# Order and timing of the accumulations, scratch stores and output turns of the seventh outer product in the closing Strassen phase

A Trainium2 kernel in Tile, reviewed for correctness before it was run.

## The reference

~~~python
import numpy as np
import jax
import jax.numpy as jnp
def _softmax(x, axis=-1):
    return jax.nn.softmax(x, axis=axis)
def _gelu(x):
    return jax.nn.gelu(x, approximate=True)
def _silu(x):
    return jax.nn.silu(x)
def _sigmoid(x):
    return jax.nn.sigmoid(x)
def _layernorm(x, axis=-1, eps=1e-05):
    m = jnp.mean(x, axis=axis, keepdims=True)
    v = jnp.var(x, axis=axis, keepdims=True)
    return (x - m) / jnp.sqrt(v + eps)
def _scatter_add(tgt, idx, src, axis=0):
    return tgt.at[idx].add(src)
def _segment_sum(src, seg, n):
    return jax.ops.segment_sum(src, seg, n)
kernel_name = 'mk_prb_d1_jaxref_r4_306c30'
def setup_inputs(seed: int=0):
    np.random.seed(seed)
    _w = jnp.asarray
    def _L0_attn_setup():
        import jax, jax.numpy as jnp
        import numpy as np
        import math
        NH, NKV, D = (32, 8, 128)
        def _alibi_slopes(n):
            cp2 = 2 ** math.floor(math.log2(n))
            base = 2.0 ** (-8.0 / cp2)
            slopes = base ** np.arange(1, cp2 + 1, dtype=np.float32)
            if cp2 != n:
                extra_base = 2.0 ** (-4.0 / cp2)
                extra = extra_base ** np.arange(1, 1 + 2 * (n - cp2), 2, dtype=np.float32)
                slopes = np.concatenate([slopes, extra])
            return slopes.astype(np.float32)
        key = jax.random.key(seed)
        k1, k2, k3 = jax.random.split(key, 3)
        B, S, H = (4, 256, 1024)
        qkv_out = NH * D + 2 * NKV * D
        return {'hidden_states': jax.random.normal(k1, (B, S, H), jnp.float32) * 0.02, 'w_qkv': jax.random.normal(k2, (H, qkv_out), jnp.float32) * 0.02, 'w_o': jax.random.normal(k3, (NH * D, H), jnp.float32) * 0.02}
    _L0_attn_in = _L0_attn_setup()
    def _L0_ffn_setup():
        import jax, jax.numpy as jnp
        import numpy as np
        RANKS = (8, 16, 32, 64)
        TOPK = 1
        SCALING = 1.0 / 4
        key = jax.random.key(seed)
        ks = jax.random.split(key, 7)
        D_IN, D_OUT, MAX_R, N_RANKS = (1024, 1024, 64, len(RANKS))
        B_, S_ = (4, 512)
        return {'hidden_states': jax.random.normal(ks[0], (B_, S_, D_IN), jnp.float32), 'W': jax.random.normal(ks[1], (D_OUT, D_IN), jnp.float32) * 0.02, 'b': jax.random.normal(ks[2], (D_OUT,), jnp.float32) * 0.02, 'A': jax.random.normal(ks[3], (MAX_R, D_IN), jnp.float32) * 0.02, 'B': jnp.zeros((D_OUT, MAX_R), jnp.float32) + jax.random.normal(ks[4], (D_OUT, MAX_R), jnp.float32) * 0.02, 'gate_w': jax.random.normal(ks[5], (N_RANKS, D_IN), jnp.float32) * 0.02, 'gate_b': jax.random.normal(ks[6], (N_RANKS,), jnp.float32) * 0.02}
    _L0_ffn_in = _L0_ffn_setup()
    _d = {'L0_attn_hidden_states': _L0_attn_in['hidden_states'], 'L0_attn_w_qkv': _L0_attn_in['w_qkv'], 'L0_attn_w_o': _L0_attn_in['w_o'], 'L0_ffn_W': _L0_ffn_in['W'], 'L0_ffn_b': _L0_ffn_in['b'], 'L0_ffn_A': _L0_ffn_in['A'], 'L0_ffn_B': _L0_ffn_in['B'], 'L0_ffn_gate_w': _L0_ffn_in['gate_w'], 'L0_ffn_gate_b': _L0_ffn_in['gate_b']}
    _x0 = _d['L0_attn_hidden_states']
    _d['L0_attn_hidden_states'] = jax.random.normal(jax.random.fold_in(jax.random.key(seed), 1), (4, 512, 1024), dtype=_x0.dtype)
    del _x0
    return _d
def reference(L0_attn_hidden_states, L0_attn_w_qkv, L0_attn_w_o, L0_ffn_W, L0_ffn_b, L0_ffn_A, L0_ffn_B, L0_ffn_gate_w, L0_ffn_gate_b):
    def _L0_attn_ref(hidden_states, w_qkv, w_o):
        import jax, jax.numpy as jnp
        import numpy as np
        import math
        NH, NKV, D = (32, 8, 128)
        def _alibi_slopes(n):
            cp2 = 2 ** math.floor(math.log2(n))
            base = 2.0 ** (-8.0 / cp2)
            slopes = base ** np.arange(1, cp2 + 1, dtype=np.float32)
            if cp2 != n:
                extra_base = 2.0 ** (-4.0 / cp2)
                extra = extra_base ** np.arange(1, 1 + 2 * (n - cp2), 2, dtype=np.float32)
                slopes = np.concatenate([slopes, extra])
            return slopes.astype(np.float32)
        B, S, H = hidden_states.shape
        G = NH // NKV
        scale = D ** (-0.5)
        qkv = hidden_states @ w_qkv
        q = qkv[..., :NH * D].reshape(B, S, NKV, G, D)
        k = qkv[..., NH * D:NH * D + NKV * D].reshape(B, S, NKV, D)
        v = qkv[..., NH * D + NKV * D:].reshape(B, S, NKV, D)
        scores = jnp.einsum('bqhgd,bkhd->bhgqk', q, k) * scale
        slopes = jnp.asarray(_alibi_slopes(NH)).reshape(NKV, G)
        pos = jnp.arange(S)
        rel = pos[:, None] - pos[None, :]
        sqrt_dist = jnp.sqrt(jnp.maximum(rel, 0).astype(jnp.float32))
        bias = -slopes[:, :, None, None] * sqrt_dist
        bias = jnp.where(rel[None, None] >= 0, bias, -jnp.inf)
        attn = jax.nn.softmax(scores + bias[None], axis=-1)
        out = jnp.einsum('bhgqk,bkhd->bqhgd', attn, v).reshape(B, S, NH * D)
        return out @ w_o
    def _L0_ffn_ref(hidden_states, W, b, A, B, gate_w, gate_b):
        import jax, jax.numpy as jnp
        import numpy as np
        RANKS = (8, 16, 32, 64)
        TOPK = 1
        SCALING = 1.0 / 4
        bsz, seq, d_in = hidden_states.shape
        out = jnp.einsum('bsd,od->bso', hidden_states, W) + b
        x = hidden_states.reshape(-1, d_in)
        scores = x @ gate_w.T + gate_b
        probs = jax.nn.softmax(scores, axis=-1)
        routing_weights, selected = jax.lax.top_k(probs, TOPK)
        routing_weights = routing_weights / jnp.sum(routing_weights, axis=-1, keepdims=True)
        lora_outputs = jnp.stack([x @ A[:r, :].T @ B[:, :r].T for r in RANKS], axis=1)
        sel = jnp.take_along_axis(lora_outputs, selected[:, :, None], axis=1)
        final = jnp.sum(sel * routing_weights[:, :, None], axis=1)
        return out + final.reshape(bsz, seq, -1)
    x = L0_attn_hidden_states
    xn = _layernorm(x, axis=-1)
    x = x + _L0_attn_ref(xn, L0_attn_w_qkv, L0_attn_w_o) + _L0_ffn_ref(xn, L0_ffn_W, L0_ffn_b, L0_ffn_A, L0_ffn_B, L0_ffn_gate_w, L0_ffn_gate_b)
    return x
_drawn_inputs = setup_inputs
def setup_inputs(seed=0):
    import zlib
    import numpy as np
    out = dict(_drawn_inputs(seed))
    spreads = {}
    factors = {'L0_ffn_b': 3.562, 'L0_ffn_gate_b': 25.518}
    for name, (base, spread) in spreads.items():
        noise = np.random.default_rng([zlib.crc32(name.encode()), seed]).standard_normal(out[name].shape)
        drawn = base * np.exp(spread * noise) if base else spread * noise
        out[name] = jnp.asarray(drawn.astype(out[name].dtype))
    for name, factor in factors.items():
        out[name] = (out[name] * factor).astype(out[name].dtype)
    return out
~~~

## The kernel before

This version passed the check below.

Parts that the change does not touch are left out, as marked.

~~~python
from collections import deque
from contextlib import ExitStack
import numpy as np
import concourse.bass as bass
import concourse.tile as tile
from concourse import mybir
from concourse.bass import ds, ts
from concourse.masks import make_identity
from concourse._compat import with_exitstack
F32 = mybir.dt.float32
AF = mybir.ActivationFunctionType
ALU = mybir.AluOpType
AX = mybir.AxisListType
PE = mybir.EngineType.PE
SP = mybir.EngineType.SP
DVE = mybir.EngineType.DVE
POOL = mybir.EngineType.Pool
P = 128
NH, NKV, D = 32, 8, 128
G = NH // NKV
RANKS = (8, 16, 32, 64)
NR = len(RANKS)
RMAX = RANKS[-1]
EPS = 1e-5
FAR = 2.0e37
BIG = 3.4e38
def alibi_slopes():
    base = 2.0 ** (-8.0 / NH)
    return [float(s) for s in base ** np.arange(1, NH + 1, dtype=np.float32)]
OUTER = (1, 2, 6, 5, 3, 7, 4)
PROJECTED = (1, 2, 6, 3, 7, 4, 5)
MIDDLE = (1, 2, 3, 6, 7, 4, 5)
SLOT = {1: 0, 7: 1, 2: 2, 4: 3, 5: 4, 6: 5, 3: 6}
SUMMED = {5: 0, 7: 1, 4: 2, 6: 3}
@with_exitstack
def kernel_body(
# ... lines 37 to 42 left out
    b: bass.AP,
    at: bass.AP,
    bt: bass.AP,
    gate_wt: bass.AP,
    gate_b: bass.AP,
    out: bass.AP,
):
    nc = tc.nc
    B, S, H = x.shape
    DOUT = wt.shape[1]
    NC = H // P
    HC = NC // 2
    NT = S // P
    NP = B // 2
    HS = S // 2
    SCALE = D ** -0.5
    KB = 5
# ... lines 60 to 64 left out
    def pool(name, **kw):
        return tc.tile_pool(name=name, bufs=1, reuse_waits="tile", **kw)
    const = ctx.enter_context(tc.tile_pool(name="const", bufs=1))
    dram = ctx.enter_context(tc.tile_pool(name="scratch", bufs=1, space=bass.MemoryType.DRAM))
    ident = const.tile([P, P], F32, tag="ident", name="ident")
    make_identity(nc, ident)
    eps = const.tile([P, 1], F32, tag="eps", name="eps")
    nc.gpsimd.memset(eps, EPS)
    warm = const.tile([P, 1], F32, tag="warm", name="warm")
    nc.scalar.activation(warm, eps, AF.Sqrt)
    def scratch(name, shape):
        return dram.tile(shape, F32, tag=name, name=name)
# ... lines 77 to 83 left out
    m_d = {i: scratch(f"m{i}", [P, 4, 2 * KB, HS]) for i in OUTER}
    c_d = {
        (n, r, c): scratch(f"c{n}_{r}{c}", [P, 2, NP, HS])
        for n in ("u", "w", "v", "y") for r in range(2) for c in range(2)
    }
    def add(eng, dst, u, v):
        return eng.tensor_tensor(dst, u, v, ALU.add)
    def sub(eng, dst, u, v):
        return eng.tensor_tensor(dst, u, v, ALU.subtract)
    def sums_a(eng, s1, s2, s3, s4, a11, a12, a21, a22):
        add(eng, s1, a21, a22)
        sub(eng, s3, a11, a21)
        sub(eng, s2, s1, a11)
# ... lines 97 to 106 left out
    class Inner:
        def __init__(self, name, bank, tmp, mult, into, base=None, after=None, late=None, begun=None):
            self.__dict__.update(
                name=name, bank=bank, tmp=tmp, mult=mult, into=into, base=base, after=after,
                late=late, begun=begun,
            )
        def read(self, dst, src, row, col):
            if self.base is None:
                nc.scalar.copy(dst, src)
            else:
                add(nc.vector, dst, src, self.base(row, col))
        def last(self, row, col, src, other):
            dst = self.into(row, col)
            add(nc.vector, dst, src, other)
            self.done(row, col)
        def done(self, row, col):
# ... lines 123 to 172 left out
    def rotation(**kinds):
        turn = {k: 0 for k in kinds}
        def bank(kind, name):
            k = kinds[kind][turn[kind] % len(kinds[kind])]
            turn[kind] += 1
            return psum.tile([P, S], F32, tag=f"bank{k}", name=f"p{kind}_{name}")
        return bank
    def normalise(xr, xn, t):
        st = stats.tile([P, 2, 6], F32, tag="bn", name=f"bn_{t}")
# ... lines 182 to 184 left out
        mv = stats.tile([P, 2], F32, tag="mv", name=f"mv_{t}")
        nc.vector.bn_aggr(mv, st)
        rstd = stats.tile([P, 1], F32, tag="rstd", name=f"rstd_{t}")
# ... lines 188 to 190 left out
        off = stats.tile([P, 1], F32, tag="off", name=f"off_{t}")
# ... lines 192 to 204 left out
    def low_rank(bank, t, chunk):
        bi = t // NT
        if t % NT == 0:
            us[bi] = stats.tile([P, NT, RMAX + NR], F32, tag="us", name=f"us_{bi}")
# ... lines 209 to 214 left out
    def route(bi):
        u = us.pop(bi)
        shape = [P, NT, NR]
        def small(tag, n=NR):
            return stats.tile([P, NT, n], F32, tag=tag, name=f"{tag}_{bi}", bufs=1)
        lg, pr, red, inv, top = small("lg"), small("pr"), small("red", 1), small("inv", 1), small("top", 1)
        nc.vector.tensor_tensor(
            lg, u[:, :, RMAX:], gb.unsqueeze(1).to_broadcast(shape), ALU.add
        )
        nc.vector.tensor_reduce(red, lg, AX.X, ALU.max)
# ... lines 225 to 227 left out
        yield
        nc.vector.tensor_reduce(red, pr, AX.X, ALU.add)
        nc.vector.reciprocal(inv, red)
        nc.vector.tensor_tensor(pr, pr, inv.to_broadcast(shape), ALU.mult)
# ... lines 232 to 257 left out
    def masked(bank, bi, u, umT):
        tr = bank("tr", f"u_{bi}")
        for t in range(NT):
            nc.tensor.transpose(tr[:RMAX, ts(t, P)], u[:, t, :RMAX], ident)
        nc.gpsimd.memset(umT[RMAX : RMAX + 1], 1.0)
        nc.scalar.copy(umT[:RMAX], tr[:RMAX])
    def project(attention):
# ... lines 265 to 267 left out
        with pool("a") as sb, tc.tile_pool(name="stats", bufs=2, reuse_waits="tile") as stats:
            ag = stats.tile([P, NC, RMAX + NR], F32, tag="ag", name="ag", bufs=1)
            gb = stats.tile([P, NR], F32, tag="gb", name="gb", bufs=1)
# ... lines 271 to 285 left out
            def buf(tag, name):
                where = ar if tag in ("w0", "x11", "xi1", "x12", "xi2") else sb
                return where.tile([P, *sizes[tag]], F32, tag=tag, name=name, bufs=counts.get(tag, 1))
# ... lines 289 to 303 left out
            NS = len(sets) // NP
# ... lines 305 to 320 left out
            class Pair:
# ... lines 322 to 325 left out
                def home(self, k):
                    i = {11: 1, 12: 2, 22: 4, 21: 7}.get(k, k)
                    self.X[k] = self.XO[i] = buf(PLACES[i], f"x{k}_{self.p}")
                    return self.X[k]
# ... lines 330 to 332 left out
                def put_by(self, i):
# ... lines 334 to 343 left out
                    yield
                def outer(self, k, engs):
                    x = self.X
                    for c in range(HC):
                        e = engs[c]
                        if k == 5:
                            add(e, x[5][:, c], x[21][:, c], x[22][:, c])
                        elif k == 7:
                            sub(e, x[21][:, c], x[11][:, c], x[21][:, c])
# ... lines 353 to 357 left out
                def inner(self, i, eng):
# ... lines 359 to 364 left out
                    self.XI[i] = {m: operand_a(m, a11, a12, a22, s) for m in range(1, 8)}
                    add(eng, s[0], a21, a22)
                    yield
                    sub(eng, s[1], s[0], a11)
# ... lines 369 to 371 left out
                    sub(eng, s[3], a12, s[1])
                    self.ready.add(i)
                    yield
            PLACES = {1: "x11", 2: "x12", 7: "x21", 4: "x22", 5: "xo5", 6: "xo6", 3: "xo3"}
            pairs = [Pair(0), Pair(1)]
            V, GP = nc.vector, nc.gpsimd
            W, TO = {}, {}
# ... lines 379 to 395 left out
            def inner_w(st, i):
# ... lines 397 to 401 left out
                t = [t[:, k] for k in range(4)]
                sums_b(nc.gpsimd, *t, b11, b12, b21, b22)
                return {m: operand_b(m, b11, b21, b22, t) for m in range(1, 8)}
            inner = {}
# ... lines 406 to 411 left out
            def item(st, i, acc):
# ... lines 413 to 415 left out
                XI = pairs[p].XI
                def mult(m, dst, start):
                    for c in range(2):
# ... lines 419 to 421 left out
                        )
                base = None if i in (1, 5) else "u"
                new = {1: "u", 3: "v", 5: "r"}.get(i)
                res = {2: (0, 0), 4: (1, 0)}.get(i)
                if new:
                    acc[new] = r4(f"{new}_{n}")
                dst = r4(f"c_{n}") if res else acc[new or "u"]
                left = [4]
                def store(t, row, col, wait):
                    in_while(wait, lambda: put(t, row, col))
                def put(t, row, col):
# ... lines 433 to 437 left out
                def after(row, col):
                    left[0] -= 1
                    if i == 5:
                        for k, place in (("v", (0, 1)), ("u", (1, 1))):
                            q, r = quarter(acc[k], row, col), quarter(dst, row, col)
                            if left[0]:
                                add(GP, q, q, r)
                            else:
                                in_while(2, lambda q=q, r=r: add(GP, q, q, r))
                                store(acc[k], *place, 14)
                    elif res and left[0] == 0:
                        store(dst, *res, 3)
                b_t = acc.get(base)
                return Inner(
                    n, bank, tmp, mult,
                    lambda row, col: quarter(dst, row, col),
                    (lambda row, col: quarter(b_t, row, col)) if base else None,
                    after,
                )
# ... lines 457 to 460 left out
            OWN = (3, 5, 7, 9, 14, 18, 22, 26)
# ... lines 462 to 493 left out
            def need_w(st, i):
                while i not in TO.get(st, {}):
                    do(weights)
            def need(pair, i):
# ... lines 498 to 533 left out
            def tile_of_second(t):
# ... lines 535 to 563 left out
                yield from pause(4)
                add(V, high, low, high)
                yield
                sub(V, low, xf_t[:, :HC], low)
# ... lines 568 to 584 left out
            def weights_put_by(turn):
# ... lines 586 to 606 left out
                def busy(eng):
                    held = pace[2] > pace[4] if eng is GP else own_sums()
                    return held or taken.get(eng, -9) > pace[2] - 2
                yield from pause(9 * turn)
                for n in range(turn, len(pieces), 3):
# ... lines 612 to 630 left out
                    pin(nc.sync.dma_start(out=dst, in_=w))
                    put_by.add(key)
                    yield from pause(6)
            def once(f, *args):
# ... lines 635 to 639 left out
            def hand_over(a, b, i):
                soon.append(pause(2))
                soon.append(once(b.take, i))
                at = PROJECTED.index(i)
                if at:
                    soon.append(b.inner(PROJECTED[at - 1], V))
                if i == 5:
                    soon.extend([pause(6), b.inner(5, V)])
# ... lines 648 to 650 left out
            def stream():
# ... lines 652 to 656 left out
                bring(4, flat(homes[2])[:, :H])
                nc.sync.dma_start(out=ag[:, :, :RMAX], in_=at.rearrange("(c p) r -> p c r", p=P))
                nc.sync.dma_start(out=ag[:, :, RMAX:], in_=gate_wt.rearrange("(c p) r -> p c r", p=P))
                bring(5, flat(homes[2])[:, H:])
                nc.gpsimd.dma_start(out=gb, in_=gate_b.partition_broadcast(P))
                for t, k in ((6, "xi7"), (7, "xi4")):
                    bring(t, buf(k, f"in_{k}").rearrange("p a b c -> p (a b c)")[:, :H])
# ... lines 664 to 679 left out
                for st in sets[:2]:
# ... lines 681 to 683 left out
                    if st == sets[0]:
# ... lines 685 to 687 left out
                        for k in (5, 6):
                            soon.append(a.outer(k, (V, V, V, V)))
                        soon.append(a.inner(6, V))
                        soon.extend(ranks_of_first(NT + t) for t in range(NT))
                later.extend([pause(9), routing(0), routing(1)])
                for j in (3, 7, 4, 5):
                    if j in (3, 7):
                        soon.append(a.outer(j, (V, V, V, V)))
                    soon.append(a.inner(j, GP if j == 4 else V))
                later.extend(a.put_by(j) for j in OUTER)
# ... lines 698 to 703 left out
                for k, st in enumerate(sets):
# ... lines 705 to 710 left out
                    for i in PROJECTED:
# ... lines 712 to 718 left out
                        pace[3] = k > 0 and k not in (NS - 1, NS)
                        pace[4] = pace[2] + {1: 0, 5: 4}.get(i, 9)
                        if k == len(sets) - 1 and i == 3:
                            done_first.__exit__(None, None, None)
# ... lines 723 to 741 left out
    def attend(front, begin):
        early = pool("bq", side="right")
        with ExitStack() as stack:
# ... lines 745 to 753 left out
            def buf(tag, name):
                where = sq if tag in queries else sb
                return where.tile([P, *sizes[tag]], F32, tag=tag, name=name, bufs=counts.get(tag, 1))
# ... lines 757 to 768 left out
            dist = buf("dist", "dist")
            nc.gpsimd.iota(
                dist, [[-1, S]], base=S - P, channel_multiplier=1,
                allow_small_or_imprecise_dtypes=True,
            )
            nc.vector.tensor_scalar_max(dist, dist, 0.0)
            nc.scalar.activation(dist, dist, AF.Sqrt)
            nc.gpsimd.affine_select(
                out=dist, in_=dist, compare_op=ALU.is_ge, fill=FAR,
                base=S - P, pattern=[[-1, S]], channel_multiplier=1,
            )
            def distances(u):
# ... lines 781 to 792 left out
            def scores(u, i):
# ... lines 794 to 796 left out
                tot = sb.tile([P, G], F32, tag=f"tot{i}", name=f"tot_{m}", bufs=2)
                pr = PR[u, i] = buf(f"p{i}", f"p_{m}")
                for g in range(G):
# ... lines 800 to 803 left out
                    low = sb.tile([P, 1], F32, tag=f"low{g}", name=f"low_{m}_{g}", bufs=2)
                    nc.vector.tensor_tensor_reduce(
                        pr[:, g], sc[:, :n], bias[p, h][:, g, S - n :], -SCALE, BIG,
                        ALU.add, ALU.min, low,
                    )
                    nc.scalar.activation(
# ... lines 810 to 812 left out
                for g in range(G):
                    nc.gpsimd.tensor_scalar(
                        pr[:, g], pr[:, g], tot[:, g : g + 1], 1.0, ALU.mult, ALU.mult
                    )
            PT, OS = {}, {}
# ... lines 818 to 837 left out
            def outer_sums(p, h, tokens=slice(0, S)):
# ... lines 839 to 843 left out
                sums_a(
                    nc.vector if (p, h) == last else nc.gpsimd, t[:, 0], t[:, 1], a[2], t[:, 2], *a
                )
                return o[1], OS[p, h]
            def middle_sums(p, h, which, of, t, kept):
                g = len(which)
                a = t.rearrange("p (g e) (r k) -> p g e r k", g=g, r=2) if of == "o" else t.rearrange(
# ... lines 851 to 853 left out
                n = f"{p}_{h}_{which[0]}"
                m = buf("ot", f"ot_{n}")[:, : (3 + kept) * g].rearrange("p (s g) k -> p s g k", g=g)
                s1, s2, s4 = [m[:, k] for k in range(3)]
                s3 = m[:, 3] if kept else a21
                eng = nc.gpsimd if of == "o" and not kept else nc.vector
                kb, kp = divmod(h + 2, KB)
                queue = nc.gpsimd if (p, h) == last and not kept else nc.sync
                d = [s_d[i][:, :, p, kb, kp] for i in which]
                if kept:
                    for k in range(g):
                        nc.sync.dma_start(out=d[k][:, 0:4:2], in_=a[:, k, :, 0])
                        nc.sync.dma_start(out=d[k][:, 3], in_=a[:, k, 1, 1])
                pin(add(eng, s1, a21, a22))
                yield
                pin(sub(eng, s2, s1, a11))
# ... lines 869 to 872 left out
                for k in range(g):
                    if kept:
                        nc.sync.dma_start(out=d[k][:, 1], in_=s3[:, k])
                    else:
# ... lines 877 to 960 left out
    QUARTERS = [(0, 0), (0, 1), (1, 0), (1, 1)]
    order = [(i, m) for i in OUTER for m in MIDDLE]
    pin = tc.keep_in_program_order
    class Operands:
# ... lines 965 to 970 left out
        def load(self, r, f, near=None):
# ... lines 972 to 974 left out
            t = self.a[r, f] = home.tile([P, KB, HS], F32, tag=tag, name=f"{tag}_{self.n}")
# ... lines 976 to 979 left out
        def load_weights(self):
            i, m = self.i, self.m
            w = self.third.tile([P, 2 * KB, HS], F32, tag="w" + "xyz"[self.n % 3], name=f"w_{self.n}")
# ... lines 983 to 994 left out
        def tokens(self, k):
            a, s = self.a, self.s
            if k != 3:
                home, n = (self.home, 1) if k == 1 else (self.homes[2], 2)
                s[k] = home.tile([P, KB, HS], F32, tag=f"s{k}", name=f"s{k}_{self.n}", bufs=n)
            if k == 1:
                pin(add(nc.vector, s[1], a[1, 0], a[1, 1]))
            elif k == 2:
                pin(sub(nc.vector, s[2], s[1], a[0, 0]))
# ... lines 1004 to 1006 left out
                s[3] = a[1, 0]
                pin(sub(nc.vector, s[3], a[0, 0], a[1, 0]))
        def weights(self, k):
            b, t = self.b, self.t
            home, n = (self.home, 1) if k < 3 else (self.homes[2], 2)
            t[k] = home.tile([P, KB, P], F32, tag=f"t{k}", name=f"t{k}_{self.n}", bufs=n)
            u, v = {
                1: (b[0, 1], b[0, 0]), 2: (b[1, 1], t[1]), 3: (b[1, 1], b[0, 1]),
                4: (b[1, 0], t.get(2)),
            }[k]
            pin(sub(nc.vector if self.n == 1 and k > 2 else nc.gpsimd, t[k], u, v))
        def steps(self, m, bk, start):
            a, b, s, t = self.a, self.b, self.s, self.t
            x = a.get({1: (0, 0), 2: (0, 1), 4: (1, 1)}.get(m))
            if x is None:
                x = s[{3: 4, 5: 1, 6: 2, 7: 3}[m]]
            w = {1: b[0, 0], 2: b[1, 0], 3: b[1, 1]}.get(m)
            if w is None:
                w = t[{4: 4, 5: 1, 6: 2, 7: 3}[m]]
            yield from chunks(bk, w, x, start)
        def plain(self, row, col, bk):
            for f in range(2):
                yield from chunks(bk, self.b[f, col], self.a[row, f], f == 0, f == 1)
    def chunks(bk, w, x, start, stop=True):
        for k in range(KB):
            nc.tensor.matmul(
                bk, w[:, k], x[:, k], start=start and k == 0, stop=stop and k == KB - 1,
                skip_group_check=True,
            )
            yield
    class Plain:
        late = None
        def __init__(self, name, bank, ops, into, base, after, begun):
            self.__dict__.update(
                name=name, bank=bank, ops=ops, into=into, base=base, after=after, begun=begun
            )
        def quarter(self, kind, row, col):
            bk = self.begun.get((row, col))
            if bk is None:
                bk = self.bank(kind, f"{self.name}_{row}{col}")
                for _ in self.ops.plain(row, col, bk):
                    pass
            dst = self.into(row, col)
            if self.base is None:
                nc.scalar.copy(dst, bk)
            else:
                add(nc.vector, dst, bk, self.base(row, col))
            self.after(row, col)
        def m1(self):
            self.quarter("c", 0, 0)
        def m5(self):
            self.quarter("d", 0, 1)
        def m6(self):
            self.quarter("a", 1, 0)
        def m3(self):
            self.quarter("d", 1, 1)
        def m2(self):
            pass
        m7 = m4 = m2
    RANKED = {2: (0, 0), 3: (0, 1), 7: (1, 1), 4: (1, 2)}
    def finish(sb, homes, ops, begun):
        bank_of = rotation(c=(3, 0), d=(2, 4), a=(5, 1), tr=(6, 7))
        def bank(kind, name):
            t = bank_of(kind, name)
            return t if kind == "tr" else t[:, :HS]
        def tmp(tag, name):
            return sb.tile([P, HS], F32, tag=tag, name=f"{tag}_{name}", bufs=2)
        def r4(name, tag="r4"):
            return sb.tile([P, 2, NP, HS], F32, tag=tag, name=name, bufs={"r4": 8, "u": 2}[tag])
        def quarter(t, row, col):
            return t[:, col, row]
        for tags, shape, n in (
            ("x", [NP, 2, HS], 4), ("btb", [DOUT], 1), ("um", [NP, S], 1), ("lw", [12, P], 1),
            ("r4", [2, NP, HS], 8), ("t4", [KB, P], 2), ("u", [2, NP, HS], 2),
            ("m1 m5 m6", [HS], 2), ("wz", [2 * KB, HS], 1), ("sa10z sa11z", [KB, HS], 1),
            ("s2 s4", [KB, HS], 2), ("t3", [KB, P], 2),
        ):
            for tag in tags.split():
                rank = tag in ("btb", "um", "lw")
                sb.tile([RMAX + 1 if rank else P, *shape], F32, tag=tag, name=f"lay_{tag}", bufs=n)
        low = {}
        def of(n):
            if n not in ops:
                ops[n] = Operands(n, homes)
            return ops[n]
        def low_rank(i):
            row, col = RANKED[i]
            if "b" not in low:
                t = low["b"] = sb.tile([RMAX + 1, DOUT], F32, tag="btb", name="btb")
                nc.sync.dma_start(out=t[:RMAX, :], in_=bt)
                nc.sync.dma_start(out=t[RMAX : RMAX + 1, :], in_=b.unsqueeze(0))
            if low.get("row") != row:
                low["row"] = row
                u = low["u"] = sb.tile([RMAX + 1, NP, S], F32, tag="um", name=f"um_{i}")
                for p in range(NP):
                    nc.sync.dma_start(out=u[:, p], in_=um_d[2 * p + row])
            if low.get("col") != col:
                low["col"] = col
                w = low["w"] = sb.tile(
                    [RMAX + 1, 12, P], F32, tag="lw", name=f"lw_{i}"
                )[:, :9].rearrange("p (a b) k -> p a b k", b=3)
                c = [
                    low["b"][:, ts(j, S)].rearrange("p (a b k) -> p a b k", a=2, b=2) for j in range(2)
                ]
                if col == 2:
                    pin(sub(nc.gpsimd, w[:, :2, :2], c[0], c[1]))
                else:
                    nc.scalar.copy(w[:, :2, :2], c[col])
                pin(sub(nc.gpsimd, w[:, 2, :2], w[:, 0, :2], w[:, 1, :2]))
                pin(sub(nc.gpsimd, w[:, :, 2], w[:, :, 0], w[:, :, 1]))
        leaving, stored, now = deque(), [], [0]
        def send():
            for s in [s for s in stored if s[0] <= now[0]]:
                stored.remove(s)
                s[1]()
        def store(dst, src, wait=3):
            stored.append((
                now[0] + wait, lambda: pin(nc.scalar.dma_start(out=dst, in_=src))
            ))
        def rows(t, p, row, col, r, c):
            at = (2 * p + row) * NT + 2 * r
            return t[:, at : at + 2, ds(col * S + c * HS, HS)]
        def leave(t, where, wait=None):
            n = "_".join(str(k) for k in where)
            x_t = sb.tile([P, NP, 2, HS], F32, tag="x", name=f"x_{n}", bufs=4)
            def arrive():
                for p in range(NP):
                    pin(nc.scalar.dma_start(out=x_t[:, p], in_=rows(xf, p, *where)))
            stored.append((now[0], arrive))
            def turn(p):
                tr = bank("tr", f"f_{n}_{p}").rearrange("p (a b k) -> p a b k", a=2, b=2)
                for k in range(2):
                    for j in range(2):
                        nc.tensor.transpose(tr[:, k, j], t[:, j, p, ts(k, P)], ident)
                y = x_t[:, p].rearrange("p a (b k) -> p a b k", b=2)
                pin(add(nc.vector, y, tr, y))
                store(rows(outf, p, *where), x_t[:, p], 1)
            if wait is None:
                return turn
            for p in range(NP):
                leaving.append((now[0] + wait, lambda p=p: turn(p)))
        BASE = {2: "u", 6: "u", 5: "w", 3: "v", 4: "y"}
        KEPT = {1: "u", 6: "w", 5: "v"}
        PLACE = {2: (0, 0), 3: (0, 1), 4: (1, 0)}
        def taken(name, i, r, c):
            t = r4(f"{name}_{i}_{r}{c}")
            pin(nc.sync.dma_start(out=t, in_=c_d[name, r, c]))
            return t
        class Outer:
            def __init__(self, i):
                self.i, self.base, self.t, self.given = i, BASE.get(i), {}, {}
            def prefetch(self, m):
                for at in {2: [(0, 0)], 3: [(0, 1)], 4: [(1, 0)], 7: [(1, 1)]}.get(m, []):
                    if self.base:
                        self.given[at] = taken(self.base, self.i, *at)
                for at in {2: [(0, 0)], 4: [(1, 0)], 5: [(0, 1), (1, 1)]}.get(m, []):
                    if self.i == 7:
                        self.given[at] = [taken(k, 7, *at) for k in "wv"]
            def done(self, at, t):
                i = self.i
                if i in KEPT:
                    store(c_d[(KEPT[i], *at)], t)
                elif i in PLACE:
                    leave(t, (*PLACE[i], *at), 3)
                else:
                    y, v = self.given.pop(at)
                    pin(add(nc.gpsimd, y, y, t))
                    store(c_d[("y", *at)], y)
                    pin(add(nc.gpsimd, v, v, t))
                    leave(v, (1, 1, *at), 7)
        def item(n, outer):
            i, m = order[n]
            name = f"{i}_{m}"
            o = ops[n]
            t = outer.t
            has = outer.base is not None
            base = None
            if m == 1:
                dst = t["u"] = r4(f"u_{i}", "u")
            elif m in (6, 7):
                dst = base = t["u"]
            elif m == 3 and has:
                dst = base = outer.given.pop((0, 1))
            else:
                dst = r4(f"x_{name}")
                if m in (2, 4):
                    base = t["u"]
            t[m] = dst
            left = [4]
            final = n == len(order) - 1
            def after(row, col):
                left[0] -= 1
                if final:
                    if left[0] == 3:
                        u = t["u"]
                        pin(add(nc.gpsimd, u, u, outer.given.pop((1, 1))))
                        turns = [leave(t[3], (*PLACE[i], 0, 1)), leave(u, (*PLACE[i], 1, 1))]
                        for w, p, f in ((3, 0, 0), (4, 0, 1), (4, 1, 0), (4, 1, 1)):
                            leaving.append((now[0] + w, lambda p=p, f=turns[f]: f(p)))
                    q = quarter(dst, row, col)
                    for acc, eng in ((t[3], nc.vector), (t["u"], nc.gpsimd if left[0] else nc.vector)):
                        a = quarter(acc, row, col)
                        pin(add(eng, a, a, q))
                    return
                if left[0]:
                    return
                if m in (2, 4):
                    at = {2: (0, 0), 4: (1, 0)}[m]
                    if has:
                        pin(add(nc.gpsimd, dst, dst, outer.given.pop(at)))
                    outer.done(at, dst)
                elif m == 6:
                    pin(add(nc.gpsimd, t[3], t[3], dst))
                elif m == 5:
                    pin(add(nc.vector, t[3], t[3], dst))
                    outer.done((0, 1), t[3])
                    pin(add(nc.gpsimd, dst, dst, t["u"]))
                    if has:
                        pin(add(nc.gpsimd, dst, dst, outer.given.pop((1, 1))))
                    outer.done((1, 1), dst)
            def into(row, col):
                return quarter(dst, row, col)
            def base_of(row, col):
                return quarter(base, row, col)
            if n == 0:
                return Plain(name, bank, o, into, None, after, begun)
            def mult(l, bk, start):
                if i in RANKED and m in RANKED and l in RANKED:
                    (_, _), (r, c), (p, d) = RANKED[i], RANKED[m], RANKED[l]
                    nc.tensor.matmul(
                        bk, low["w"][:, c, d], low["u"][:, p, ts(r, HS)], start=start, stop=False,
                        skip_group_check=True,
                    )
                    start = False
                for _ in o.steps(l, bk, start):
                    pass
            return Inner(name, bank, tmp, mult, into, base_of if base is not None else None, after)
        def beside(n, slot):
            if n + 1 < len(order):
                nxt = of(n + 1)
                {1: lambda: n and (nxt.tokens(1), nxt.weights(1)), 2: lambda: (nxt.tokens(2), n and nxt.weights(2)),
                 3: lambda: nxt.weights(3), 4: lambda: (nxt.tokens(4), nxt.weights(4)),
                 5: lambda: nxt.tokens(3)}.get(slot, lambda: None)()
            if n + 2 < len(order):
                o = of(n + 2)
                {2: lambda: o.load(1, 0), 3: lambda: (o.load(1, 1), o.load_weights()),
                 4: lambda: o.load(0, 0), 6: lambda: o.load(0, 1)}.get(slot, lambda: None)()
            now[0] += 1
            send()
            if leaving and leaving[0][0] <= now[0]:
                leaving.popleft()[1]()
        outers = {}
        prev = None
        for n, (i, m) in enumerate(order):
            if m == 1:
                outers[i] = Outer(i)
                if i in RANKED:
                    low_rank(i)
            if n + 1 < len(order) and order[n + 1][1] != 1:
                outers[i].prefetch(order[n + 1][1])
            it = item(n, outers[i])
            it.m1()
            beside(n, 1)
            it.m5()
            beside(n, 2)
            if prev is not None:
                prev.m4()
            beside(n, 3)
            for slot, step in ((4, it.m6), (5, it.m3), (6, it.m2), (7, it.m7)):
                step()
                beside(n, slot)
            prev = it
        prev.m4()
        while leaving or stored:
            now[0] += 9
            send()
            if leaving:
                leaving.popleft()[1]()
    psum = ctx.enter_context(pool("psum", space=bass.MemoryType.PSUM))
    homes, begun = [], {}
    ops = {n: None for n in range(2)}
    def lay(home, k):
        for tag, shape in (
            ("w" + k, [2 * KB, HS]), ("sa00", [KB, HS]), ("sa01", [KB, HS]), (f"sa10{k}", [KB, HS]),
            (f"sa11{k}", [KB, HS]), ("s1", [KB, HS]), ("t1", [KB, P]), ("t2", [KB, P]),
        ):
            home.tile([P, *shape], F32, tag=tag, name=f"lay_{tag}_{k}")
    def bring(n, *parts):
        if ops[n] is None:
            ops[n] = Operands(n, homes)
        for rc in parts:
            if rc == "w":
                ops[n].load_weights()
            else:
                ops[n].load(*rc)
    def second_home(o):
        homes.append(ctx.enter_context(pool("c1b", side="right")))
        lay(homes[1], "y")
        ops[0].load(1, 1, o[:, 0, :HS])
        bring(1, (0, 0), (1, 0))
        ops[1].load(1, 1, o[:, 1, :HS])
        bring(1, "w", (0, 1))
    def begin():
        bank = rotation(a=(0,), b=(1,))
        for kind, rc in (("a", (0, 0)), ("b", (0, 1))):
            begun[rc] = bank(kind, "begun")[:, :HS]
            yield from ops[0].plain(*rc, begun[rc])
    with tc.manual_schedule(engines={PE, SP}):
        attention = attend(
            (
                lambda: bring(0, "w", *QUARTERS[:3]), second_home,
                lambda: (ops[1].weights(1), ops[1].weights(2)), lambda: ops[1].tokens(1),
            ),
            begin,
        )
        project(lambda: next(attention))
    with tc.manual_schedule(engines={PE}):
        with pool("c1") as home:
            homes.append(home)
            lay(home, "x")
            next(attention, None)
            with pool("c2") as sb:
                homes.append(sb)
                finish(sb, homes, ops, begun)
def kernel(**inputs):
    import concourse.bacc as _bacc
    import concourse.tile as _tile
    from concourse import mybir as _mybir
    from concourse.bass_utils import run_bass_kernel_spmd as _run
    given = {k: np.asarray(v) for k, v in inputs.items()}
    ordered = [
        ("x", given["L0_attn_hidden_states"]),
        ("w_qkv", given["L0_attn_w_qkv"]),
        ("w_o", given["L0_attn_w_o"]),
        ("wt", given["L0_ffn_W"].T),
        ("b", given["L0_ffn_b"]),
        ("at", given["L0_ffn_A"].T),
        ("bt", given["L0_ffn_B"].T),
        ("gate_wt", given["L0_ffn_gate_w"].T),
        ("gate_b", given["L0_ffn_gate_b"]),
    ]
    nc = _bacc.Bacc("TRN2", target_bir_lowering=False, num_devices=1)
    arrays, args = {}, []
    for name, a in ordered:
        a = np.ascontiguousarray(a)
        arrays[f"in_{name}_dram"] = a
        args.append(
            nc.dram_tensor(f"in_{name}_dram", a.shape, _mybir.dt.from_np(a.dtype), kind="ExternalInput").ap()
        )
    shape = given["L0_attn_hidden_states"].shape
    args.append(
        nc.dram_tensor("out_0_dram", shape, _mybir.dt.from_np(np.dtype("float32")), kind="ExternalOutput").ap()
    )
    with _tile.TileContext(nc) as tc:
        kernel_body(tc, *args)
    r = _run(nc, [arrays], core_ids=[0])
    return r.results[0]["out_0_dram"]
~~~

## The change

For outer product 7, each finished quarter feeds two accumulators: `v`, which becomes a block of the output, and `y`, which goes to DRAM scratch for outer product 4. The change adds into `v` first and lets it leave one tick sooner. The `y` sums collect in a list that a new `keep()` empties once all the `v` sums of the item are issued, and their stores go out one tick later. The GpSimd work that the output transposes wait for should therefore come first.

~~~diff
--- before.py
+++ after.py
@@ -1153,9 +1153,9 @@
             pin(nc.sync.dma_start(out=t, in_=c_d[name, r, c]))
             return t
         class Outer:
             def __init__(self, i):
-                self.i, self.base, self.t, self.given = i, BASE.get(i), {}, {}
+                self.i, self.base, self.t, self.given, self.kept = i, BASE.get(i), {}, {}, []
             def prefetch(self, m):
                 for at in {2: [(0, 0)], 3: [(0, 1)], 4: [(1, 0)], 7: [(1, 1)]}.get(m, []):
                     if self.base:
                         self.given[at] = taken(self.base, self.i, *at)
@@ -1169,12 +1169,16 @@
                 elif i in PLACE:
                     leave(t, (*PLACE[i], *at), 3)
                 else:
                     y, v = self.given.pop(at)
+                    pin(add(nc.gpsimd, v, v, t))
+                    leave(v, (1, 1, *at), 6)
+                    self.kept.append((at, y, t))
+            def keep(self):
+                for at, y, t in self.kept:
                     pin(add(nc.gpsimd, y, y, t))
-                    store(c_d[("y", *at)], y)
-                    pin(add(nc.gpsimd, v, v, t))
-                    leave(v, (1, 1, *at), 7)
+                    store(c_d[("y", *at)], y, 4)
+                self.kept.clear()
         def item(n, outer):
             i, m = order[n]
             name = f"{i}_{m}"
             o = ops[n]
@@ -1214,8 +1218,9 @@
                     at = {2: (0, 0), 4: (1, 0)}[m]
                     if has:
                         pin(add(nc.gpsimd, dst, dst, outer.given.pop(at)))
                     outer.done(at, dst)
+                    outer.keep()
                 elif m == 6:
                     pin(add(nc.gpsimd, t[3], t[3], dst))
                 elif m == 5:
                     pin(add(nc.vector, t[3], t[3], dst))
@@ -1223,8 +1228,9 @@
                     pin(add(nc.gpsimd, dst, dst, t["u"]))
                     if has:
                         pin(add(nc.gpsimd, dst, dst, outer.given.pop((1, 1))))
                     outer.done((1, 1), dst)
+                    outer.keep()
             def into(row, col):
                 return quarter(dst, row, col)
             def base_of(row, col):
                 return quarter(base, row, col)
~~~

## The check

The check is the build for the chip, then a run in the instruction-level simulator with its race detector on. The run must end, and the outputs must be finite and agree with the reference within bounds. The ways it can end:

A. it passes
B. a data race: two accesses to the same memory (SBUF, PSUM or DRAM) that nothing orders, a PSUM bank conflict among them
C. a semaphore race: a wait that different increments can meet, or an increment or clear that is not ordered with a wait and can change what the wait sees
D. deadlock or hang: instructions wait on each other for ever, whether the build finds the cycle, the simulator stops, or the run times out
E. NaN or inf turns up in an output or on the way
F. wrong values: finite, but they differ from the reference by more than the check allows
G. a read of memory that was never written or still holds another tile's data, or an access out of bounds
H. the build refuses the kernel: no space, an operand or instruction that the hardware rules do not allow, or a check of the builder such as low-precision accumulation
I. the chip stops the program with an error

## The review, before the run

Only outer product 7 reaches the changed branch of `done`: `KEPT` holds 1, 6, 5 and `PLACE` holds 2, 3, 4. For every other `i`, `kept` is empty and `keep()` does nothing.

**Scratch `c_d["y", r, c]`, the riskiest place.** The ACT queue writes it through the deferred `store(c_d[("y", *at)], y, 4)`. SP reads it in `taken("y", 4, ...)`. The dependency is tracked only if the store is emitted before the load.
- `beside` advances `now` seven times per item, so at item n, slot s, `now` = 7n+s. Item n finishes in `prev.m4()` of the next trip, at 7(n+1)+2. Part of `Inner` is not shown, but no step of the item comes after `m4`.
- Item 41 (7, m=5) finishes at 296. Its y01 and y11 stores fall due at 300, in `beside(42, 6)`.
- y01 is loaded by `prefetch(3)` at the start of n=43, after tick 301. y11 is loaded at n=45. The closest margin is one tick and it holds.
- y00 is stored at 265 and loaded at n=42. y10 is stored at 293 and loaded at n=46.
- The two DMAs are on different queues. By the Trainium skill's page "DMA: Bandwidth & Descriptors", only the completion semaphore orders them. The scratch tile's read-after-write dependency supplies that wait.

**Slots of `r4`, eight.** The tightest stretch is n=40 to 42.
- n=40: x_7_3, w10, v10, w01, v01, w11, v11 and x_7_4 make 8.
- Tick 289: item 40 finishes. `keep()` runs in the same callback, so x_7_4 still has its last use here.
- x_7_5's first write comes through `into`. The m1, m5 and m6 products have their own temporaries, so this should be at `m3`, tick 291. It takes x_7_4's slot, making 8 again.
- w10 is now stored at 293 instead of 292, still before y00 is loaded at the start of n=42 (tick 294). The live tiles are then x_7_3, v10, w01, v01, w11, v11, x_7_5 and y00, which is 8.
- Tick 296: x_7_3 and x_7_5 die in the same callback. v10 dies at 296 instead of 297.

The count never exceeds 8 in program order, so no first write waits for a release emitted later.

**Slots of `x`, four.** v10's tile arrives at 290 and its stores go out at 296 and 297. The two tiles of item 41 arrive at 297, turn at 302 to 305 and are stored by 306. At most three are live.

**The `leaving` queue.** It is FIFO and pops one entry per tick. Item 36 uses 267 and 268, item 40 uses 295 and 296, and item 41 uses 302 to 305. Item 43's first entry is due at 313. No entry blocks another.

**Values.** `y` and `v` are separate tiles, and neither add writes `t`. In m=5, `t[3]` is final before `done((0, 1), t[3])`, and `dst` receives `t["u"]` and is final before `done((1, 1), dst)`. Nothing modifies either before `keep()`. Each tile gets the same addends in the same order.

**Closures.** `store` binds `dst` and `src` as arguments, so the loop in `keep` has no late-binding fault. `kept` is cleared after each use.

**Queue cycles.** GpSimd now runs v01, `dst += u`, v11, y01, y11. The ACT stores at 300 wait for the last two, and the PE turns at 302 wait for the v sums. All these waits point backward in program order, so no cycle forms.

**PSUM.** The turns still alternate whole banks 6 and 7 through `bank("tr", ...)`, with tracked reuse. Only their place among the matmuls moves by one tick. Shapes, dtypes and SBUF layout are unchanged.

The place that deserves the least trust is the full `r4` ring around n=41 to 42, where w10's release is now one tick before the y00 load.

A 0.90, B 0.01, C 0.01, D 0.04, E 0.005, F 0.015, G 0.01, H 0.005, I 0.005

Forecast: A.

## The result

The version passed the check. It also gave the right result on a Trainium2 chip.

## An earlier try

An earlier version of this change produced NaN or inf:

~~~text
NonfiniteError: cy_01_172 has 131072 nan elements, 100%
~~~

From that version to this one:

~~~diff
--- before.py
+++ after.py
@@ -1170,19 +1170,19 @@
                     leave(t, (*PLACE[i], *at), 3)
                 else:
                     y, v = self.given.pop(at)
                     pin(add(nc.gpsimd, v, v, t))
                     leave(v, (1, 1, *at), 6)
                     self.kept.append((at, y, t))
             def keep(self):
                 for at, y, t in self.kept:
                     pin(add(nc.gpsimd, y, y, t))
-                    store(c_d[("y", *at)], y, 4 * len(self.kept))
+                    store(c_d[("y", *at)], y, 4)
                 self.kept.clear()
         def item(n, outer):
             i, m = order[n]
             name = f"{i}_{m}"
             o = ops[n]
             t = outer.t
             has = outer.base is not None
             base = None
             if m == 1:
~~~

## Which parts matter

Each of these was run through the same check:

- the change without its part at lines 1218 to 1218 (from `elif m == 6:`) of the kernel before: deadlocked ("DeadlockException: Deadlock detected! / Tile v_7_11_18860 (needed by I-18861, InstDMACopy from kernel.py::1153) is waiting for a slot of tag 'r4' of pool 'c2' (bufs=8); all of that tag's slots are held by v_7_01_18856, v_7_10_18775, w_7_00_18411, w_7_01_18854, w_7_10_18773, w_7_11_18858, x_7_2_18518, x_7_3_18603. / If the tiles on a line above must be live at the same time, raise bufs= for their tag or give some of them another tag.")

## Why

**The `y` scratch between outer products 7 and 4.** `store(c_d[("y", *at)], y, 4)` only appends to `stored`. `send()` emits the ACT-queue store once `now` reaches the due tick. The load is emitted by `taken` at the start of a trip. Tile can make the load wait only for a store emitted before it.

- `order` puts (7, m=5) at n=41 and (4, m=1) at n=42. `now` is 7n+s after `beside(n, s)`.
- Item 41 finishes in `prev.m4()` of trip 42, its last step (part of `Inner` is not printed), at tick 294+2 = 296. Its `y` stores fall due at 300 and leave in `beside(42, 6)`.
- `prefetch(3)` loads y01 at the start of n=43, after tick 301. A due tick of 301 would still be in time; 302 would not.

The earlier try decides this place. It had `4 * len(self.kept)`. After m=5 the list holds two entries, so the wait was 8 and the due tick 304, in `beside(43, 3)`. The load of y01 was emitted about three ticks before its store, so it read scratch that had never been written. The error names `cy_01` and 131072 elements at 100%. That is the whole tile: 128 × 2 × 2 × 256, with `NP` = 2 and `HS` = 256.

The other three quarters had room in the earlier try. y00 and y10 came from one-entry lists, so their wait was 4 in both versions. y11, also due at 304, is loaded at n=45, after tick 315.

**The eight `r4` slots.** `kept` keeps `y` and `t` in use until `keep()` runs. In this version the call after `outer.done(at, dst)` empties it in the same callback, so x_7_2 is finished with after m=2 and x_7_4 after m=4. w_7_00 and w_7_10 are finished with once their stores, emitted four ticks later, are done.

The run without that call decides this place too. In code order:
- w_7_00, x_7_2 and x_7_3 are written first.
- w_7_10 and v_7_10 follow, from `prefetch(4)` at n=39.
- `prefetch(5)` at n=40 writes w_7_01, v_7_01, w_7_11 and then v_7_11.
- The only `keep()` left comes last, at the end of m=5.

The first eight of these are exactly the holders the tool lists, and v_7_11 is the ninth. Its load waits for a slot. Neither w_7_00 nor x_7_2 can be freed before the deferred `pin(add(nc.gpsimd, y, y, t))`, and w_7_00 is also read by the store after it. That add is pinned on GpSimd behind `add(nc.gpsimd, v, v, t)`, which reads v_7_11. The wait closes on itself.

The other holders free nothing first. Their last uses come at item 41's end or later, or need x_7_4, and x_7_4's first write comes after v_7_11's in code order. With the call in place, w_7_00 and x_7_2 are gone, and n=40 holds seven tiles plus x_7_4.

**Values.** `y` and `v` are separate tiles, and neither add writes `t`. At m=5 both `t[3]` and `dst` are final before their `done` call. Postponing the `y` add therefore changes no addend.

**Not settled.** Leaving out the second `keep()` was not run; by the code, y01 and y11 would never be stored. A wait of 5 or 6 was not run. A later w_7_10 store around the y00 load at n=42 was not run either; that store sits on the ACT queue and does not read y00, so a stall rather than a deadlock is possible. Nothing shown says whether the reorder saves time.

## On a chip

This version also gave the right result on a Trainium2 chip. The Trainium skill's page "DMA: Bandwidth & Descriptors" says only the completion semaphore orders two such DMAs as the ACT store and the SP load of `c_d["y", ...]`, so correctness rests on that wait and not on the queues. Nothing shown says what never-written DRAM scratch holds on the chip, so a load placed too early, as in the earlier try, need not show up there as NaN.

## The review in hindsight

The forecast was right, and two steps decided it.

The first was the tick count "Its y01 and y11 stores fall due at 300", set against the load after 301. The review called this the closest margin. The earlier try, due at 304, failed at exactly that tile, `cy_01`.

The second was the `r4` count at n=40 with the remark that "`keep()` runs in the same callback". Without the call in the m=2/m=4 branch, the build stopped at that trip. Seven of the eight tiles the review lists there appear in the message: six as holders and v_7_11 as the waiter. The remaining two holders, w_7_00 and x_7_2, are the ones the missing call would have finished with after m=2.

One real flaw is that the review names two places as the weakest. It heads the scratch `c_d["y", r, c]` "the riskiest place", then closes by giving the least trust to the w10 release before the y00 load at n=42. No run above fails there, and the w10 store does not depend on that load. Its own numbers made y01's store-before-load margin the better choice, because a slip there is silent at build and reads unwritten scratch.

## What to carry to other kernels

When a change moves a deferred store, write down the tick at which it is emitted and the tick at which the matching load is emitted, for every index. Dependency tracking cannot help a load that precedes its store in program order, and here a wait of 8 instead of 4 turned a whole tile into NaN. When adds are collected in a list, each entry keeps its tiles' slots at least until the list is emptied, and a tile that is then stored keeps its slot until that store is done. Count the ring up to those points, and check whether the emptying work is pinned behind something that needs a new slot.
